# A change to a kernel

A Trainium2 kernel in raw Bass. Each change is traced through the code before it is run; then its result is given, and at the end why.

## The inputs

From the reference program:

~~~python
kernel_name = 'mk_sandwich_d4_jaxref_r8_53e42c'
~~~

The reference program's inputs, by name, type and shape:

~~~text
L0_attn_x: float32 [2, 1024, 512]
L0_attn_Wq: float32 [512, 16, 32]
L0_attn_bq: float32 [16, 32]
L0_attn_Wk: float32 [512, 16, 1]
L0_attn_bk: float32 [16, 1]
L0_attn_Wv: float32 [512, 16, 1]
L0_attn_bv: float32 [16, 1]
L0_ffn_gate_w: float32 [1792, 512]
L0_ffn_gate_su: float32 [1792, 4]
L0_ffn_gate_sv: float32 [4, 512]
L0_ffn_up_w: float32 [1792, 512]
L0_ffn_up_su: float32 [1792, 4]
L0_ffn_up_sv: float32 [4, 512]
L0_ffn_down_w: float32 [512, 1792]
L0_ffn_down_su: float32 [512, 4]
L0_ffn_down_sv: float32 [4, 1792]
L1_attn_Wqkv: float32 [512, 544]
L1_attn_Wo: float32 [512, 512]
L1_ffn_sign: float32 [512, 512]
L1_ffn_scale: float32 []
L2_attn_in_proj_w: float32 [10304, 512]
L2_attn_conv_weight: float32 [6144, 4]
L2_attn_conv_bias: float32 [6144]
L2_attn_dt_bias: float32 [64]
L2_attn_A_log: float32 [64]
L2_attn_D: float32 [64]
L2_attn_norm_weight: float32 [4096]
L2_attn_out_proj_w: float32 [512, 4096]
L2_ffn_scaling0: float32 [512]
L2_ffn_scaling2: float32 [512]
L2_ffn_scaling4: float32 [512]
L2_ffn_bias: float32 [512]
L2_ffn_w1_bits: int32 [512, 512]
L2_ffn_w3_bits: int32 [512, 512]
L3_attn_Wqkv: float32 [512, 384]
L3_attn_bqkv: float32 [384]
L3_attn_Wo: float32 [128, 512]
L3_attn_bo: float32 [512]
L3_ffn_gate_qweight: int32 [64, 1376]
L3_ffn_gate_scales: float16 [4, 1376]
L3_ffn_gate_zeros: int32 [4, 172]
L3_ffn_up_qweight: int32 [64, 1376]
L3_ffn_up_scales: float16 [4, 1376]
L3_ffn_up_zeros: int32 [4, 172]
L3_ffn_down_qweight: int32 [172, 512]
L3_ffn_down_scales: float16 [11, 512]
L3_ffn_down_zeros: int32 [11, 64]
~~~

## The kernel

This version passes the check below. Parts that the changes do not touch are left out, as marked.

~~~python
from contextlib import ExitStack, contextmanager
import numpy as np
import concourse.bass as bass
from concourse import mybir
F32 = mybir.dt.float32
F16 = mybir.dt.float16
I32 = mybir.dt.int32
ALU = mybir.AluOpType
ACT = mybir.ActivationFunctionType
AXX = mybir.AxisListType.X
ds = bass.ds
P = 128
TOK = 2048
NT = TOK // P
NB = 2
TPB = NT // NB
# ... lines 17 to 20 left out
KT = C // P
# ... lines 22 to 26 left out
RANK = 4
# ... lines 28 to 49 left out
def loop(eng, n, *tallies):
    outside = [(t.base, t.off) for t, _ in tallies]
# ... lines 52 to 59 left out
def build(nc, A, start=0, stop=8):
    yb = 1 if start == 0 else 0
    ctx = ExitStack()
    with ctx:
# ... lines 64 to 78 left out
        arena = sb("arena", [P, 38100], F32)
        def carve(at, shape, dt):
            n = int(np.prod(shape))
            words = n if dt in (F32, I32) else n // 2
            v = arena[:, at // 4:at // 4 + words]
# ... lines 84 to 248 left out
        for c in range(4):
            for k in range(KT):
                for m, (h_, l_) in enumerate(((gh, gl), (uh, ul))):
# ... lines 252 to 268 left out
        def steps0():
            steps, made = [], 0
            def chunk(n=1):
                nonlocal made
                for _ in range(n):
# ... lines 274 to 308 left out
            for g in range(NG):
# ... lines 310 to 319 left out
                if g + 1 < NG:
                    add(after, 1, ("qkv", g + 1))
                    for q, part in enumerate(ATTN0[1:]):
# ... lines 323 to 335 left out
                chunk(len(chunks))
                steps += [("tile", g, j) for j in range(GT)]
            return steps
        STEPS0 = steps0()
        w1_rk = sem("w1_rk")
        w1_raw = [sem(f"w1_raw{q}") for q in range(RAW1)]
        w1_fac = sem("w1_fac")
        w1_made = sem("w1_made")
        w1_ps = sem("w1_ps")
        w_eff = sem("w_eff")
        w_hi = sem("w_hi")
        w_lo = sem("w_lo")
        gate_ready = sem("gate_ready")
        up_ready = sem("up_ready")
        silu_ok = sem("silu_ok")
        hid_ok = sem("hid_ok")
        hid_hi = sem("hid_hi")
        hid_lo = sem("hid_lo")
        H2, D2 = 32, 16
        QR = 3 * D2
        HALF = 64
        a2_qs = carve(0, [H2 // 2, TPB * P], F16)
        a2_p = carve(65536, [8, 4 * P], F32)
        a2_wh = carve(122880, [KT, 544], F16)
        a2_wl = carve(127232, [KT, 544], F16)
        a2_oh = carve(90624, [KT, C], F16)
        a2_ol = carve(94720, [KT, C], F16)
        a2_qh = carve(98816, [KT, GW], F16)
        a2_ql = carve(102912, [KT, GW], F16)
        a2_ks = [carve(107008, [TPB * P], F16), carve(133664, [TPB * P], F16)]
        a2_kh = carve(109056, [TPB * P], F16)
        a2_kl = carve(111104, [TPB * P], F16)
        VW = 32
        a2_v = [carve(119072, [TPB, VW], F32), carve(135712, [TPB, VW], F32)]
        a2_mx = carve(90112, [2, 2, H2], F32)
        a2_z = carve(120096, [P], F16)
        a2_p2 = carve(81920, [4, 4 * P], F32)
        a2_ps = [a2_p[:, 0:4], a2_p[:, 4:8], a2_p2]
        a2_ac = [carve(120352, [4 * P], F32), carve(131584, [4 * P], F32)]
        a2_ar = carve(113696, [H2, D2], F32)
        a2_ah = carve(115744, [KT, P], F16)
        a2_al = carve(116768, [KT, P], F16)
        a2_mt = carve(117920, [P], F16)
        a2_rd = carve(118176, [H2], F32)
        a2_cm = carve(32768, [2, 3, P], F16)
        a2_raw = carve(131584, [2, 544], F32)
        a2_rwo = carve(65536, [KT, C], F32)
        a2_in = sem("a2_in")
        a2_whi = sem("a2_whi")
        a2_wlo = sem("a2_wlo")
        a2_khi = sem("a2_khi")
        a2_qhi = sem("a2_qhi")
        a2_dma = sem("a2_dma")
        a2_ms = sem("a2_ms")
        a2_md = sem("a2_md")
        a2_mc = sem("a2_mc")
        a2_mrow = sem("a2_mrow")
        a2_s = sem("a2_s")
        a2_e = sem("a2_e")
        a2_pv = sem("a2_pv")
        a2_ev = sem("a2_ev")
        a2_at = sem("a2_at")
        a2_o = sem("a2_o")
        a2_tr = sem("a2_tr")
        a2_thi = sem("a2_thi")
        a2_tlo = sem("a2_tlo")
        WITHIN2 = (4, 6, 8, 10)
        LAST1 = 3
        KDMA, HDMA = 3 * 2, 3 * 8
        QDMA = KDMA + HDMA * 2
        def max_units(t):
            n = (t + 1) * P
            units = []
            for first, w in ((0, min(n, 512)), (512, n - 512)):
                if w > 0:
                    units += [(g * (H2 // 2) + h, 512 // w, first, w) for h in range(0, H2 // 2, 512 // w)
                              for g in range(2)]
            return units
        def masks2(half, part):
            v = a2_cm[half * HALF:(half + 1) * HALF, (half + part) % 2]
# ... lines 416 to 422 stand in the diff
                 ("x_scale", 19), ("x_norm", 20), ("x", 21), ("hi", 22), ("lo", 23))
        LEAD2 = 7
# ... lines 425 to 454 stand in the diff
            return ring, when
        RING2, WHEN2 = plan2()
        AT2 = {piece: r for r, piece in enumerate(RING2)}
        DONE2 = [max(r for r, piece in enumerate(RING2) if piece[:2] == ("max", p)) for p in range(NT)]
        def tails2():
            at, s = {}, 0
            for p in range(NT - 1):
                s = max(first2[p + 1], s + 23 if p else 0)
                for what, j in TAIL2:
                    at.setdefault(s + j, []).append((what, p))
            return at
        TAILS2 = tails2()
        def steps2():
            steps, r, rows, slot3 = [], 0, 0, -1
            for p, (b, t) in enumerate(SEQ2):
                for i in range(units2[p]):
                    now = first2[p] + i
                    if now > max(TAILS2) and slot3 < WITHIN3 and (now - max(TAILS2)) % 4 == 0:
                        steps.append(("ffn", slot3))
                        slot3 += 1
                    if p == 13 and i == 0:
                        steps.append(("ffn_weights", 0))
                    if p >= EARLY4 and i == 0:
                        steps.append(("piece", p - EARLY4))
# ... lines 479 to 485 stand in the diff
                        steps.append(("tile", p))
                    steps.append(("score", p, i))
                    if i % 4 == 2:
                        if i >= 4:
                            steps.append(("value", p, i // 4 - 1))
                            if i // 4 == t + 1:
                                steps.append(("evacuate", p, 0))
                        elif p:
                            steps.append(("value", p - 1, 2 * SEQ2[p - 1][1] + 1))
                            steps.append(("evacuate", p - 1, 1))
                    steps += TAILS2.get(now, [])
            p = NT - 1
            assert max(TAILS2) < first2[NT]
            steps += [("value", p, 2 * SEQ2[p][1] + 1), ("evacuate", p, 1)]
            ahead = [what for what, _ in TAIL2[:8]]
            for n in range(slot3, len(ENTRY3) + 4):
                steps.append(("ffn", n))
                if n in (LAST3 + 1, LAST3 + 2):
                    steps.append(("piece", NT - EARLY4 + n - LAST3 - 1))
                if n == LAST3 + 3:
                    steps.append(("dt_weights", 0))
                for _ in range(2 if n < LAST3 - 2 else len(ahead)):
                    if ahead:
                        steps.append((ahead.pop(0), p))
            return steps
        EARLY4 = NT - 6
        WITHIN3, LAST3 = 7, 12
        ENTRY3 = list(range(LAST3)) + [None] + list(range(LAST3, NT))
        FIRST3 = NT - 1
        def steps3(t):
            steps = []
            has = lambda e: 0 <= e < len(ENTRY3)
            if has(t - 3):
                steps.append(("hi", t - 3))
            steps.append(("stats", t))
            if has(t - 3):
                steps.append(("lo", t - 3))
            if has(t + 1) and ENTRY3[t + 1] is not None:
                steps.append(("y", t + 1))
            if has(t):
                steps += [("y_scale", t), ("y_norm", t)]
            if has(t - 2):
                steps += [("x_scale", t - 2), ("x_norm", t - 2)]
            if has(t):
                steps.append(("add", t))
            if has(t - 2):
                steps.append(("x_turn", t - 2))
            return steps
        def tile3(e):
            b, t = SEQ2[NT - 1 if ENTRY3[e] is None else ENTRY3[e]]
            return b * TPB + t
        def bank3(e):
            return ps_m if ENTRY3[e] is None else psum[:, e % 2, :]
        STEPS2 = steps2()
        slots2 = [st for st in STEPS2 if st[0] in ("score", "row")]
        SLOT2 = {st: e for e, st in enumerate(slots2)}
        group2 = [first2[p] // 4 for p in range(NT)]
        def paired2():
            left, unit, half = {}, {}, 1
            for what, p, *u in STEPS2:
                if what == "score":
                    half = u[0] % 2
                elif what == "ring" and RING2[p][0] == "max":
                    q, n = RING2[p][1:]
                    rest = left.setdefault(q, list(max_units(SEQ2[q][1])))
                    other = [m for m in rest if m[2] == rest[0][2] and m[0] // (H2 // 2) != half]
                    unit[q, n] = other[0] if other else rest[0]
                    rest.remove(unit[q, n])
                    half = unit[q, n][0] // (H2 // 2)
            return unit
        UNIT2 = paired2()
        s3_raw = carve(122880, [KT, C], F32)
        s3_h = carve(98816, [KT, C], F16)
        s3_l = carve(102912, [KT, C], F16)
        s3_s = carve(122400, [8], F32)
        s3_in = sem("s3_in")
        s3_scale = sem("s3_scale")
        s3_w = sem("s3_w")
        s3_sp = sem("s3_sp")
        s3_eps = sem("s3_eps")
        HS, PS, GS, KC = 64, 64, 8, 4
# ... lines 567 to 628 left out
        m4_wlo = sem("m4_wlo")
# ... lines 630 to 735 left out
        S6 = TPB * P
# ... lines 737 to 750 left out
        a6_ph = carve(57360, [TPB, P], F16)
        a6_pl = carve(59408, [TPB, P], F16)
# ... lines 753 to 788 left out
        def sp_l0_attn(sp):
# ... lines 790 to 792 left out
            row = lambda n, w: A[n].rearrange("a b -> (a b)").rearrange("(o n) -> o n", o=1).broadcast_to([P, w])
            sp.dma_start(b0q.rearrange("p d h -> p (d h)"), row("L0_attn_bq", C)).then_inc(a0_in, 16)
            sp.dma_start(b0[:, D0:2 * D0], row("L0_attn_bk", D0)).then_inc(a0_in, 16)
            sp.dma_start(b0[:, 2 * D0:], row("L0_attn_bv", D0)).then_inc(a0_in, 16)
        def sp_l0(sp):
            load_x(sp, 0)
            sp.wait_ge(w1_made, 2)
            for m, (wide, narrow) in enumerate((("gate_suT", "gate_sv"), ("up_suT", "up_sv"), ("down_sv", "down_suT"))):
                for part in range(3):
                    rows = slice(32 * part + RANK * m, 32 * part + RANK * (m + 1))
                    sp.dma_start(fac_w[rows, :], A[wide]).then_inc(w1_fac, 16)
                    sp.dma_start(fac_n[rows, m, :], A[narrow]).then_inc(w1_fac, 16)
            for i, (m, k, cols, _, _) in enumerate(chunks):
# ... lines 806 to 914 left out
        def rank(pe, i):
            m, k, cols, _, _ = chunks[i]
# ... lines 917 to 1053 left out
                elif what == "maxima":
                    dve.wait_ge(a0_ex, n + 1)
                    nc.vector.tensor_tensor(pv0, lg0, qkv0[:, :, 2 * D0:].unsqueeze(2).broadcast_to([P, GT, D0, D0]),
                                            ALU.mult)
                    ch.mark(nc.vector.tensor_reduce(sm0, lg0, AXX, ALU.add))
                elif what == "weights":
                    ch.wait(ch())
                    nc.vector.reciprocal(sm0, sm0)
                    ch.link(nc.vector.tensor_reduce(o0, pv0, AXX, ALU.add))
                    ch.link(nc.vector.tensor_tensor(o0, o0, sm0, ALU.mult))
                    ch.link(nc.vector.tensor_reduce(sc0[:, 0, :], o0, AXX, ALU.add))
                    ch.mark(nc.vector.tensor_scalar(sc0[:, 0, :], sc0[:, 0, :], 1.0 / D0, None, ALU.mult))
                elif what == "means":
                    ch.wait(ch())
                    ch.link(nc.vector.tensor_tensor(o0, o0, sc0[:, 0, :].unsqueeze(2).broadcast_to([P, GT, D0]),
                                                    ALU.subtract))
                    ch.link(nc.vector.tensor_tensor(sq0, o0, o0, ALU.mult))
                    ch.link(nc.vector.tensor_reduce(sc0[:, 3, :], sq0, AXX, ALU.add))
                    nc.vector.tensor_scalar(sc0[:, 1, :], sc0[:, 3, :], 1.0 / D0, float(EPS), ALU.mult,
                                            ALU.add).then_inc(a0_var, 1)
                elif what == "add":
                    dve.wait_ge(a0_var, 2 * n + 2)
                    ch.link(nc.vector.tensor_tensor(o0, o0, sc0[:, 2, :].unsqueeze(2).broadcast_to([P, GT, D0]), ALU.mult))
                    for j in range(GT):
                        xv = x[:, n * GT + j, :].rearrange("p (d h) -> p d h", h=H0)
                        v = nc.vector.tensor_tensor(xv, xv, o0[:, j, :].unsqueeze(2).broadcast_to([P, D0, H0]), ALU.add)
                    v.then_inc(x_sd0, 1)
                elif what == "up":
                    g, f = n, f[0]
                    i = g * F0 + f
                    dve.wait_ge(up_ready, i + 1)
                    dve.wait_ge(silu_ok, i + 1)
                    if f >= 2:
                        dve.wait_ge(hid_lo, i - 1)
                    nc.vector.scalar_tensor_tensor(out=hd1[:, f % 2, :], in0=ps_g[:, 2 * (f % 2) + 1, :], scalar=ACTS / WS,
                                                   in1=sg1[:, f % 2, :], op0=ALU.mult, op1=ALU.mult).then_inc(hid_ok, 1)
                    if f:
                        dve_l0_low(dve, g, f - 1)
                    if g == 1 and f in WITHIN2:
                        k = WITHIN2.index(f)
                        dve.wait_ge(a2_whi, k + 1)
                        nc.vector.scalar_tensor_tensor(out=a2_wl[:, k, :], in0=a2_raw[:, k % 2, :], scalar=WS,
                                                       in1=a2_wh[:, k, :], op0=ALU.mult, op1=ALU.subtract).then_inc(a2_wlo, 1)
                elif what == "hidden":
                    dve_l0_low(dve, n, F0 - 1)
                elif what == "carry":
                    Tail.dve_lo(dve, entry0("tail", n * GT + GT - 1), n * GT + GT - 1)
                elif what == "tile":
                    j = f[0]
                    i = n * GT + j
                    e = entry0("tail", i)
                    Tail.dve_y_stats(dve, ch, i, j, y_psum(j))
                    Tail.dve_y_scale(dve, ch, i, j)
                    Tail.dve_add(dve, i, i, j)
                    Tail.dve_x(dve, ch, i, e, i, j)
                    if j:
                        Tail.dve_lo(dve, e - 1, i - 1)
        def dve_l0_low(dve, g, f):
            dve.wait_ge(hid_hi, g * F0 + f + 1)
            nc.vector.tensor_tensor(hid_l[:, f, :], hd1[:, f % 2, :], hid_h[:, f, :], ALU.subtract).then_inc(hid_lo, 1)
        def sp_l1_attn(sp):
            sp.wait_ge(w_lo, len(chunks))
            for k in range(KT):
                if k >= 2:
                    sp.wait_ge(a2_wlo, k - 1)
                sp.dma_start(a2_raw[:, k % 2, :], A["L1_attn_Wqkv"][k * P:(k + 1) * P, :]).then_inc(a2_in, 16)
            arena_free(sp, 2)
            sp.dma_start(a2_rwo, A["L1_attn_Wo"].rearrange("(k p) n -> p k n", p=P)).then_inc(a2_in, 16)
            for half in range(2):
                sp.dma_start(a2_qs[row_group(half, QR, 2)], A["alibi_q"][half]).then_inc(a2_in, 16)
                for b in range(NB):
                    sp.dma_start(a2_ks[b][row_group(half, QR, 3)], A["alibi_k"]).then_inc(a2_in, 16)
            sp.dma_start(a2_cm, A["masks"]).then_inc(a2_in, 16)
            held = []
            for what, p, *u in STEPS2:
                if what == "ring":
                    piece = RING2[p]
                    if piece == ("kp", 1, 1):
                        k_rows(sp, p, 1)
                    elif piece == ("qp", 0, 1, KT - 1):
# ... lines 1134 to 1145 stand in the diff
                        sp.dma_start(s3_s[:, 0:1], A["L1_ffn_scale"].broadcast_to([P, 1])).then_inc(s3_scale, 16)
                    sp.wait_ge(a2_e, SLOT2[what, p] + 3)
                    t = SEQ2[p][1]
                    sp.dma_start(a2_qs[QR + 2:HALF + QR + 3:HALF, :, t * P:(t + 1) * P], a2_mt[0:H2]).then_inc(a2_mrow, 16)
                    if held:
                        q_rows(sp, held.pop(), 1)
        def k_rows(eng, r, b):
            eng.wait_ge(a2_md, r + 3)
            for rep, src in enumerate((a2_kh, a2_kl, a2_kh)):
                for half in range(2):
                    eng.dma_start(a2_ks[b][row_group(half, rep * D2, D2)], src[0:D2]).then_inc(a2_dma, 16)
        def q_rows(eng, r, gg, heads=range(8)):
            eng.wait_ge(a2_md, r + 3)
            for h in heads:
                for rep, src in enumerate((a2_qh, a2_qh, a2_ql)):
                    eng.dma_start(a2_qs[row_group(h // 4, rep * D2, D2), h % 4:H2 // 2:4, gg * GW:(gg + 1) * GW],
                                 src[h * D2:(h + 1) * D2]).then_inc(a2_dma, 16)
        def pool_l1_attn(pool):
            s = 2 - start
            pool.wait_ge(consts_ok, 5)
            for what, p, *u in STEPS2:
                if what == "y_sd":
                    q = p % 2
                    pool.wait_ge(y_mv, p + (NT * (s - yb) + 1))
                    nc.gpsimd.tensor_tensor(rs[:, 0, q, 0:1], sd[:, 0, q:q + 1], epsc[:, 4:5], ALU.pow).then_inc(y_sd, 1)
                elif what == "x_sd":
                    q = p % 2
                    pool.wait_ge(x_mv, p + (NT * (s + 1) + 1))
                    nc.gpsimd.tensor_tensor(rs[:, 1, q, 0:1], sd[:, 1, q:q + 1], epsc[:, 4:5], ALU.pow).then_inc(x_sd, 1)
                elif what == "ffn":
                    pool_l1_ffn(pool, p)
        def pe_l1_attn(pe):
            s = 2 - start
            pe.wait_ge(a2_wlo, KT)
            pe.wait_ge(xt_ok, NT * s + TPB)
            def key_unit(out, b, gg):
                cols = slice(b * (TPB * P) + gg * GW, b * (TPB * P) + (gg + 1) * GW)
                for k in range(KT):
                    last = three(pe, out[0:D2, :], a2_wh[:, k, C:C + D2], a2_wl[:, k, C:C + D2],
                                 xt_hi[:, k, cols], xt_lo[:, k, cols], k == 0, k == KT - 1)
                return last
            def value_unit(out, b):
                for t in range(TPB):
                    tok = slice(b * (TPB * P) + t * P, b * (TPB * P) + (t + 1) * P)
                    for k in range(KT):
                        last = three(pe, out[:, t * D2:(t + 1) * D2], xt_hi[:, k, tok], xt_lo[:, k, tok],
                                     a2_wh[:, k, C + D2:], a2_wl[:, k, C + D2:], k == 0, k == KT - 1)
                return last
            def query_unit(out, b, gg, f):
                cols = slice(b * (TPB * P) + gg * GW, b * (TPB * P) + (gg + 1) * GW)
                fc = slice(f * P, (f + 1) * P)
                for k in range(KT):
                    last = three(pe, out, a2_wh[:, k, fc], a2_wl[:, k, fc], xt_hi[:, k, cols], xt_lo[:, k, cols],
                                 k == 0, k == KT - 1)
                return last
            def max_unit(out, p, u):
                b, t = SEQ2[p]
                if u == 0 and p == 0:
                    pe.wait_ge(a2_in, 16 * 12)
                if u == 0 and t in (0, 4):
                    pe.wait_ge(a2_dma, 16 * (b * QDMA + (KDMA + HDMA if t == 0 else QDMA)))
                h0, heads, c, w = UNIT2[p, u]
                half = h0 // (H2 // 2)
                rows = row_group(half, 0, QR + 2)
                diag = c + w == (t + 1) * P
                if diag:
                    by_head = out.rearrange("p (a w) -> p a w", w=512 // heads)
                    for part in range(2):
                        unit, above, below = masks2(half, part)
                        n = P - part * HALF
                        nc.tensor.matmul(by_head[:, :, w - n:w], unit,
                                         above[:, P - n:].unsqueeze(1).broadcast_to([HALF, heads, n]),
                                         start=(part == 0), stop=False, skip_group_check=True)
                for a in range(heads):
                    last = nc.tensor.matmul(out[:, a * w:(a + 1) * w], a2_qs[rows, h0 % (H2 // 2) + a, t * P:(t + 1) * P],
                                            a2_ks[b][rows, c:c + w], start=not diag, stop=True, skip_group_check=True)
                return last
            def score_unit(p, i):
                b, t = SEQ2[p]
                k, h4 = i // 4 % (t + 1), i // 4 // (t + 1) * 4 + i % 4
                e = SLOT2["score", p, i]
                pe.wait_ge(a2_e, max(e, 2))
                out = psum[:, 3 + e % 3, :]
                rows = row_group(h4 % 2, 0, QR + 3)
                last = nc.tensor.matmul(out, a2_ks[b][rows, k * P:(k + 1) * P],
                                        a2_qs[rows, h4 // 2 * 4:h4 // 2 * 4 + 4, t * P:(t + 1) * P], start=True,
                                        stop=(k < t), skip_group_check=(k == t))
                if k == t:
                    for part in range(2):
                        unit, above, below = masks2(h4 % 2, part)
                        n = HALF + part * HALF
                        last = nc.tensor.matmul(out.rearrange("p (h q) -> p h q", h=4)[:, :, 0:n], unit,
# ... lines 1238 to 1240 left out
            def value_units(p, g):
                b, t = SEQ2[p]
                pe.wait_ge(a2_e, SLOT2["score", p, 4 * g + 3] + 3)
# ... lines 1244 to 1248 left out
            for what, p, *u in STEPS2:
                if what == "ring":
                    kind, *piece = RING2[p]
# ... lines 1252 to 1255 left out
                    if RING2[p] == ("kp", 1, 0):
                        pe.wait_ge(xt_ok, NT * (s + 1))
                    make = {"kp": key_unit, "vp": value_unit, "qp": query_unit, "max": max_unit}[kind]
                    make(psum[:, p % 3, :], *piece).then_inc(a2_ms, 1)
                elif what == "row":
                    e = SLOT2[what, p]
                    pe.wait_ge(a2_e, max(e, 2))
                    if SEQ2[p][1] > 3:
                        pe.wait_ge(a2_mc, sum(t > 3 for _, t in SEQ2[:p + 1]))
                    else:
                        pe.wait_ge(a2_md, DONE2[p] + 3)
# ... lines 1267 to 1270 left out
                elif what == "score":
                    score_unit(p, *u)
                elif what == "value":
                    b, t = SEQ2[p]
                    if p == b * TPB and u[0] == 0:
                        pe.wait_ge(a2_md, AT2["vp", b] + 3)
# ... lines 1277 to 1314 left out
        def act_l1_attn(act):
            s = 2 - start
            act.sem_inc(a2_e, 2)
            for what, p, *u in STEPS2:
                if what == "ring" and p == LAST1:
                    Tail.act_hi(act, NT * (s + 1) - 1, NT - 1)
                if what == "ring" and RING2[p] == ("vp", 0):
                    q_rows(act, AT2["qp", 0, 0, KT - 1], 0, range(6, 8))
                    k_rows(act, AT2["kp", 0, 1], 0)
                    act.wait_ge(a2_in, 16 * 12)
                    nc.scalar.activation(a2_oh, a2_rwo, ACT.Copy, scale=WS).then_inc(a2_whi, 1)
                if what == "ring":
                    kind, *piece = RING2[p]
                    bank = psum[:, p % 3, :]
                    if kind == "kp":
                        b, gg = piece
# ... lines 1331 to 1335 left out
                    elif kind == "qp":
                        b, gg, f = piece
# ... lines 1338 to 1341 left out
                elif what == "row":
# ... lines 1343 to 1347 left out
                elif what == "score":
# ... lines 1349 to 1356 left out
                elif what == "evacuate":
                    half, t = u[0], SEQ2[p][1]
# ... lines 1359 to 1368 left out
                elif what == "x_norm":
                    b, t = SEQ2[p]
                    Tail.act_x_norm(act, p + NT * (s + 1), b * TPB + t, p)
                elif what == "hi":
                    b, t = SEQ2[p]
                    act.wait_ge(x_tr, p + (NT * (s + 1) + 1))
                    nc.scalar.activation(xt_hi[:, :, ds((b * TPB + t) * P, P)], ps_m.rearrange("p (k c) -> p k c", k=KT),
# ... lines 1376 to 1378 left out
                elif what == "piece":
# ... lines 1380 to 1384 left out
        def dve_l1_attn(dve, ch):
# ... lines 1386 to 1393 left out
            for what, p, *u in STEPS2:
                if what == "ring" and p == LAST1:
                    Tail.dve_lo(dve, NT * (s + 1) - 1, NT - 1)
                if what == "ring":
                    kind, *piece = RING2[p]
                    bank = psum[:, p % 3, :]
                    if kind == "max":
                        q, unit = piece
                        h0, heads, c, w = UNIT2[q, unit]
# ... lines 1403 to 1406 left out
                    elif kind == "vp":
                        dve.wait_ge(a2_ms, p + 1)
                        nc.vector.tensor_scalar(a2_v[piece[0]][:, :, 0:D2],
                                                bank[:, 0:TPB * D2].rearrange("p (t d) -> p t d", t=TPB), 1.0 / WS, None,
                                                ALU.mult).then_inc(a2_md, 1)
                        if piece[0] == 0:
# ... lines 1413 to 1415 left out
                    elif kind == "kp":
                        kps += 1
                        dve.wait_ge(a2_khi, kps)
                        w = slice(piece[1] * GW, (piece[1] + 1) * GW)
# ... lines 1420 to 1422 left out
                    else:
                        qps += 1
                        dve.wait_ge(a2_qhi, qps)
                        f = piece[2]
                        nc.vector.scalar_tensor_tensor(out=a2_ql[:, f, :], in0=bank, scalar=0.25 / WS, in1=a2_qh[:, f, :],
                                                       op0=ALU.mult, op1=ALU.subtract).then_inc(a2_md, 1)
                elif what == "row" and SEQ2[p][1] > 3:
                    dve.wait_ge(a2_md, DONE2[p] + 3)
# ... lines 1431 to 1458 left out
                elif what == "add":
                    i, q = SEQ2[p][0] * TPB + SEQ2[p][1], p % 2
# ... lines 1461 to 1472 left out
                elif what == "lo":
                    i = SEQ2[p][0] * TPB + SEQ2[p][1]
# ... lines 1475 to 1479 left out
                elif what == "piece":
# ... lines 1481 to 1630 left out
        def sp_piece(sp, i):
            q = FIRST4[i]
            wi = A["m4_wi"].rearrange("g q p n -> p (g q) n")
            sp.dma_start(m4_raw[:, i // 7:i // 7 + 1, 0:SW], wi[:, q:q + 1, :]).then_inc(m4_ri[i // 7], 16)
        def sp_l2_attn(sp):
            sp.wait_ge(a2_at, 2 * NT)
            sp.wait_ge(m4_wlo, 6 + 2)
            for i in (6, 7):
                sp_piece(sp, i)
            row = lambda n: A[n].rearrange("(o n) -> o n", o=1).broadcast_to([P, HS])
            sp.dma_start(m4_dr, A["m4_dt"]).then_inc(m4_cin, 16)
            sp.dma_start(m4_db, row("L2_attn_dt_bias")).then_inc(m4_cin, 16)
            sp.dma_start(m4_na, row("L2_attn_A_log")).then_inc(m4_cin, 16)
# ... lines 1644 to 1648 left out
            def fetch(q, src, at, w):
                sp.dma_start(m4_raw[:, q % 2:q % 2 + 1, 0:w], src[:, ds(at, 1), :]).then_inc(m4_ri[q % 2], 16)
# ... lines 1651 to 1654 left out
            def group(gi):
                for q in range(KT):
                    sp.wait_ge(m4_wlo, gi * QS + (QI + q + 1))
                    fetch(q, wo, gi * KT + q, C)
                if not is_last(gi):
                    sp.wait_ge(m4_nwk, gi + 1)
                    sp.dma_start(m4_pn.unsqueeze(1), A["m4_par"][:, ds(gi + 1, 1), :]).then_inc(m4_pi, 16)
                    for q in range(QI):
                        sp.wait_ge(m4_wlo, gi * QS + (QS + q + 1))
# ... lines 1664 to 1684 left out
        def dve_piece(dve, gi, j):
# ... lines 1686 to 1691 left out
            nc.vector.scalar_tensor_tensor(out=m4_wl[:, wc[0], wc[1]], in0=raw, scalar=w, in1=m4_wh[:, wc[0], wc[1]],
                                           op0=ALU.mult, op1=ALU.subtract).then_inc(m4_wlo, 1)
# ... lines 1694 to 1698 left out
        def dve_first_piece(dve, i):
            q = FIRST4[i]
            if i == 0:
                dve.sem_inc(m4_wlo, 2)
            dve.wait_ge(m4_whi, i + 1)
            w = slice(q // KT * SW, (q // KT + 1) * SW)
            nc.vector.scalar_tensor_tensor(out=m4_wl[:, q % KT, w], in0=m4_raw[:, i // 7, :], scalar=WS,
                                           in1=m4_wh[:, q % KT, w], op0=ALU.mult, op1=ALU.subtract).then_inc(m4_wlo, 1)
# ... lines 1707 to 1995 left out
        def stepped(dve, gi, j):
# ... lines 1997 to 2000 left out
            for q, d in enumerate((m4_dtp, m4_dt2)):
# ... lines 2002 to 2182 left out
        def in_proj(pe, gi, x, q):
            if x == 0 and q == 0:
                pe.wait_ge(m4_wlo, gi * QS + ((QI if isinstance(gi, int) and gi == 0 else KT) + 2))
            if x == 0 and q == 5:
                pe.wait_ge(m4_wlo, gi * QS + (QI + 2))
# ... lines 2188 to 2193 left out
        def decay_sums(pe, gi):
            pe.wait_ge(m4_fk, decay_task(gi) + 1)
            for n, a in enumerate((m4_ah, m4_al)):
# ... lines 2197 to 2255 left out
        def out_proj(pe, gi, j, after=None):
# ... lines 2257 to 2264 left out
            if j == 0:
                pe.wait_ge(m4_wlo, gi * QS + (QS + 2))
# ... lines 2267 to 2272 left out
        def late_steps():
# ... lines 2274 to 2285 left out
            def weights(n):
                for _ in range(n):
# ... lines 2288 to 2384 left out
        def sp_late(sp):
            sp.wait_ge(m4_ok, GS * CG + 1)
            row = lambda n, a, w: A[n][a:a + w].rearrange("(o n) -> o n", o=1).broadcast_to([P, w])
# ... lines 2388 to 2391 left out
            sp.dma_start(s5_s4, row("L2_ffn_scaling4", 0, C)).then_inc(s5_in, 16)
            sp.dma_start(s5_b, row("L2_ffn_bias", 0, C)).then_inc(s5_in, 16)
# ... lines 2394 to 2396 left out
            sp.dma_start(a6_bo, row("L3_attn_bo", 0, C)).then_inc(a6_in, 16)
# ... lines 2398 to 2406 left out
        def pool_late(pool, ch):
            less = {}
            pool.wait_ge(x_back, 32)
            for what, u, *f in STEPS5:
# ... lines 2411 to 2423 left out
                elif what == "w_part":
# ... lines 2425 to 2433 left out
                    else:
                        rows, view, high, low = part7(u)
# ... lines 2436 to 2455 left out
        def act_late(act):
            for what, u, *f in STEPS5:
# ... lines 2458 to 2502 left out
                elif what == "w_open":
# ... lines 2504 to 2506 left out
                    rows, view, _, _ = part7(u)
# ... lines 2508 to 2665 left out
        def pe_late(pe):
            pe.wait_ge(m4_ok, GS * CG + 1)
            for what, u, *f in STEPS5:
# ... lines 2669 to 2731 left out
                elif what == "scores":
                    b, tok = u // TPB, slice(u * P, (u + 1) * P)
# ... lines 2734 to 2745 left out
                elif what == "turn":
# ... lines 2747 to 2749 left out
                    for k in range(TPB):
# ... lines 2751 to 2753 left out
                elif what == "value":
                    b = u // TPB
                    pe.wait_ge(a6_tlo, u + 1)
                    for k in range(TPB):
                        last = three(pe, psum[:, pair(u), 0:P], a6_vh[:, b * TPB + k, :], a6_vl[:, b * TPB + k, :],
                                     a6_ph[:, k, :], a6_pl[:, k, :], k == 0, k == TPB - 1)
# ... lines 2760 to 2785 left out
        def loads7(i):
            return sum(KT if m < 2 else 1 for m, c, rows in pieces7[i % 2:i + 1:2])
        def zeros_in7(i):
            return sum(16 if m < 2 else 32 for m, c, rows in pieces7[i % 2:i + 1:2])
        def part7(i):
            m, c, rows = pieces7[i]
            n = rows * 8
            if m < 2:
                at, w = blocks7[c]
                return n, (lambda t: t[:, 0:KT * w].rearrange("p (k n) -> p k n", k=KT)), (g7, u7)[m][:, :, at:at + w], None
            return n, (lambda t: t[0:n, 0:C]), d7h[0:n, c, :], d7l[0:n, c, :]
        def sp_l3_ffn(sp):
# ... lines 2798 to 2800 left out
            for i, (m, c, rows) in enumerate(pieces7):
# ... lines 2802 to 2804 left out
                if m < 2:
                    at, w = blocks7[c]
                    for k in range(KT):
                        src = qw[16 * k:16 * k + 16, at:at + w].unsqueeze(1).broadcast_to([16, 8, w])
                        sp.dma_start(q7[:, i % 2, k * w:(k + 1) * w], src).then_inc(q7_in[i % 2], 16)
                else:
                    src = qw[16 * c:16 * c + rows, :].unsqueeze(1).broadcast_to([rows, 8, C])
                    sp.dma_start(q7[0:rows * 8, i % 2, 0:C], src).then_inc(q7_in[i % 2], 16)
                if i >= 2:
                    sp.wait_ge(w_eff, W7 + i - 1)
                if m < 2:
                    zs = zeros7_gu[m * KT:(m + 1) * KT, at // 2:(at + w) // 2].unsqueeze(0).broadcast_to([P, KT, w // 2])
# ... lines 2817 to 2844 left out
        def pe_l3_ffn(pe):
# ... lines 2846 to 2859 left out
            for n in range(N7):
# ... lines 2861 to 2866 left out
                for m, (mat, ready) in enumerate(((g7, gate_ready), (u7, up_ready))):
# ... lines 2868 to 2924 left out
        def dve_l3_ffn(dve, ch):
# ... lines 2926 to 2955 left out
            def piece(i):
# ... lines 2957 to 2966 left out
            for n in range(N7 + 2):
# ... lines 2968 to 2983 left out
                if n in BESIDE7:
                    piece(BESIDE7[n])
# ... lines 2986 to 3017 left out
        def _(sp):
# ... lines 3019 to 3029 left out
        def _(pool):
# ... lines 3031 to 3042 left out
        def _(pe):
# ... lines 3044 to 3053 left out
        def _(act):
# ... lines 3055 to 3065 left out
        def _(dve):
# ... lines 3067 to 3126 left out
def lay_out(i):
    t = lambda a: np.ascontiguousarray(np.asarray(a).T)
    cols = lambda a: np.ascontiguousarray(np.asarray(a).reshape(-1, P).T)
    return {
# ... lines 3131 to 3139 left out
        **{f"L3_ffn_{m}_{w}": i[f"L3_ffn_{m}_{w}"] for m in ("gate", "up", "down")
# ... lines 3141 to 3149 left out
def kernel(**inputs):
# ... lines 3151 to 3154 left out
    A = {k: nc.dram_tensor(k, a.shape, mybir.dt.from_np(a.dtype), kind="ExternalInput").ap()
         for k, a in arrays.items()}
    A["out"] = nc.dram_tensor("out", (2, 1024, 512), F32, kind="ExternalOutput").ap()
    build(nc, A)
    return run_bass_kernel_spmd(nc, [arrays], core_ids=[0]).results[0]["out"]
~~~

## The check

Each version is built for the chip and then run in the instruction-level simulator with its race detector on. The run must end, and the outputs must be finite and agree with the reference within bounds. A version can fail by a data race, a semaphore race, a deadlock, NaN or inf, wrong values, a read of memory that it has not written, or a refusal by the build. The simulator fills memory that was never written with NaN and refuses most reads of bytes that still belong to an earlier tile. The race detector takes semaphore waits and drains, with what follows from them, as order. Queue order serves between TensorE's matmuls and transposes, except in the row-tile case below; on another engine it does not order a compute instruction's write after an earlier compute instruction's read, whatever the distance. It also counts as data races, when nothing orders them, two engines on one PSUM bank and 32-partition quadrant, reads included; two matmuls from different row tiles of one tiling mode into one bank and quadrant; and two Pool instructions in which different Q7 cores both read or both write the same 16 partitions, the cores being counted from each operand's start partition. A wait on an engine's compute instruction covers its earlier compute instructions. Most reads of SBUF or PSUM bytes last written under another tensor's name are refused, padding included.

## Change 1, to the kernel above

~~~diff
--- before.py
+++ after.py
@@ -416,7 +416,7 @@
             return v[:, 0, :], v[:, 1, :], v[:, 2, :]
         def row_group(half, first, n):
             return slice(half * HALF + first, half * HALF + first + n)
-        SEQ2 = [(0, t) for t in range(TPB)] + [(1, t) for t in (0, 3, 1, 4, 2, 5, 6, 7)]
+        SEQ2 = [(0, t) for t in range(TPB)] + [(1, t) for t in (0, 3, 2, 1, 4, 5, 6, 7)]
         POS2 = {b * TPB + t: p for p, (b, t) in enumerate(SEQ2)}
         TAIL2 = (("heads0", 1), ("o0", 2), ("heads1", 4), ("o1", 5), ("turn", 7), ("turn_hi", 8), ("turn_lo", 9),
                  ("project", 11), ("y_stats", 13), ("y_sd", 14), ("y_scale", 15), ("y_norm", 16), ("add", 17), ("x_sd", 18),
@@ -425,30 +425,29 @@
         units2 = [8 * (t + 1) for _, t in SEQ2]
         first2 = [sum(units2[:p]) for p in range(NT + 1)]
         def plan2():
-            ring, when = [], []
-            def feed(p, at):
-                us = max_units(SEQ2[p][1])
-                for u in range(len(us)):
-                    ring.append(("max", p, u))
-                    when.append(at(u, len(us)))
-            for piece in [("qp", 0, 0, f) for f in range(KT)] + [("kp", 0, 0), ("kp", 0, 1), ("vp", 0)]:
-                ring.append(piece)
-                when.append(-1)
-            feed(0, lambda u, n: -1)
-            for p in range(NT - 1):
-                b, t = SEQ2[p]
-                start, n = first2[p] - LEAD2, units2[p]
-                if p == TPB - 1:
-                    pieces = [("kp", 1, 0), ("kp", 1, 1)] + [("qp", 1, 0, f) for f in range(KT)] + [("vp", 1)]
-                    for i, piece in enumerate(pieces):
-                        ring.append(piece)
-                        when.append(first2[p] + 3 * i)
-                    start, n = start + n - 8, 8
-                if (b, t) in ((0, 1), (1, 3)):
-                    for f in range(KT):
-                        ring.append(("qp", b, 1, f))
-                        when.append(first2[p] + 2 * f)
-                feed(p + 1, lambda u, m: start + (u + 1) * n / m)
+            ring = []
+            def feed(units, start, n):
+                for i, unit in enumerate(units):
+                    ring.append((start + (i + 1) * n / len(units), unit))
+            of_tile = lambda p: [("max", p, u) for u in range(len(max_units(SEQ2[p][1])))]
+            for piece in [("qp", 0, 0, f) for f in range(KT)] + [("kp", 0, 0), ("kp", 0, 1), ("vp", 0)] + of_tile(0):
+                ring.append((-1, piece))
+            for f in range(KT):
+                ring.append((first2[1] + 2 * f, ("qp", 0, 1, f)))
+            for p in range(TPB - 1):
+                feed(of_tile(p + 1), first2[p] - LEAD2, units2[p])
+            for i, piece in enumerate([("kp", 1, 0), ("kp", 1, 1)] + [("qp", 1, 0, f) for f in range(KT)]):
+                ring.append((first2[TPB - 2] + 6 * i, piece))
+            last = TPB - 1
+            ring.append((first2[last] + 3, ("vp", 1)))
+            feed(of_tile(last + 1) + of_tile(last + 2) + of_tile(last + 3), first2[last] - LEAD2, units2[last])
+            for f in range(KT):
+                ring.append((first2[last + 1] + f, ("qp", 1, 1, f)))
+            feed(of_tile(last + 4), first2[last + 1] - LEAD2, 4 * LEAD2)
+            far = [unit for p in range(last + 5, NT) for unit in of_tile(p)]
+            feed(far, first2[last + 1] + 3 * LEAD2, first2[NT - 1] - first2[last + 1] - 4 * LEAD2)
+            ring.sort(key=lambda entry: entry[0])
+            when, ring = [at for at, _ in ring], [unit for _, unit in ring]
             for r in range(len(ring) - 2, -1, -1):
                 if ring[r][0] == "max":
                     when[r] = min(when[r], when[r + 1] - 1 / 1.6 if ring[r + 1][0] == "max" else when[r])
@@ -479,7 +478,7 @@
                     while r < len(RING2) and (WHEN2[r] <= now or RING2[r] == ("max", p, RING2[r][-1])):
                         steps.append(("ring", r))
                         r += 1
-                    while rows < NT and DONE2[rows] < r and (rows <= p or now >= first2[p + 1] - LEAD2 + 1):
+                    while rows < NT and DONE2[rows] < r and (rows <= p or DONE2[rows] + 3 < r):
                         steps.append(("row", rows))
                         rows += 1
                     if i == 0:
@@ -1134,12 +1133,13 @@
                         held.append(p)
                     elif piece[0] == "qp" and piece[3] == KT - 1:
                         q_rows(sp, p, piece[2], range(8) if piece[1] else range(6))
+                elif what == "score" and p + 1 >= EARLY4 and u[0] == units2[p] - LEAD2:
+                    if p + 1 < NT:
+                        if p + 1 > EARLY4:
+                            sp.wait_ge(m4_wlo, p + 1 - EARLY4 + 2)
+                        sp_piece(sp, p + 1 - EARLY4)
                 elif what == "row":
-                    if p >= EARLY4:
-                        if p > EARLY4:
-                            sp.wait_ge(m4_wlo, p - EARLY4 + 2)
-                        sp_piece(sp, p - EARLY4)
-                    if p == 11:
+                    if p == 12:
                         sp.wait_ge(a2_md, AT2["qp", 1, 1, KT - 1] + 3)
                         sp.wait_ge(a2_dma, 16 * 2 * QDMA)
                         sp.dma_start(s3_raw, A["L1_ffn_sign"].rearrange("(k p) n -> p k n", p=P)).then_inc(s3_in, 16)
~~~

### Trace

1. The diff, hunk by hunk.
   - `SEQ2`: batch 1 becomes t = 0,3,2,1,4,5,6,7. This alters `units2`, `first2` and the a2_qs column order.
   - `plan2`: the ring was appended in order. Now it holds (time, unit) pairs sorted by time. This alters `RING2`, `WHEN2`, `AT2`, `DONE2`, and the PSUM banks `psum[:, p % 3, :]`.
   - `steps2`: the early-row condition becomes `DONE2[rows] + 3 < r`.
   - SP: `sp_piece` moves from the "row" step to a "score" step. The s3_raw load moves from row 11 to row 12.

2. Numbers. `units2` = 8(t+1), so first2 = 0, 8, 24, 48, 80, 120, 168, 224, 288, 296, 328, 352, 368, 408, 456, 512, 576. `max_units` gives 8 units for t=0, 16 for t=1 (w=256, two heads, two groups), 32 for t=2 and t=3, 40 for t=4, 48 for t=5, 64 for t=6 and t=7.

3. Batch 1 end of the ring. kp(1,0), kp(1,1) stand at 168 and 174, and qp(1,0,f) at 180 to 198. The maxima of tiles 8, 9, 10 run from 217 to 281. Does max(8,0) find its queries and keys? `max_unit` waits a2_dma for 16*(54+30), which counts kp(1) with 6 transfers and qp(1,0) with 24. Both are issued earlier in the ring, so this closes.

4. qp(1,1,f) stands at 288 to 291 and overwrites a2_qs columns 512 to 1023. The last batch 0 reader is tile 7, whose scores are slots 224 to 287. SP's `q_rows` waits a2_md at r+3, and those increments follow ring matmuls that PE issued after those scores. PE completes matmuls in program order per the Trainium skill's TensorE page. Tile 11 (t=1) reads only columns 128 to 255. Tile 12 starts near 309.9 with t=4 and waits a2_dma for 16*108. This closes.

5. s3_raw at bytes 122880 to 131072 overlays a2_wh and most of a2_wl. The last readers are vp(1) at 227 and qp(1,1,3) at 291. The load waits a2_md for `AT2["qp", 1, 1, KT - 1] + 3`. Tile 12's maxima end near 345, so row 12 comes before the ffn_weights step at 408. No harm is visible.

6. `sp_piece`. EARLY4 is 10, so p = 9..14 give pieces 0..5 at u = units2[p]-7, for example 25 at p=9. The piece steps of ACT and DVE stand at the start of tiles 10..15. Piece i waits m4_wlo at i+2, and DVE gives 2 up front plus one per piece, so the previous piece is finished. No cycle shows.

7. Front of the ring, batch 0. The initial pieces are appended with time -1: qp(0,0,0..3), kp(0,0), kp(0,1), vp(0), then max(0,0..7). The first trip of `for p in range(TPB - 1): feed(of_tile(p + 1), first2[p] - LEAD2, units2[p])` has start = 0 - 7 = -7 and n = 8 over 16 units. The times are -7 + (i+1)*0.5: -6.5, -6.0, ... For i=10 this is -1.5, for i=11 it is -1.0.

8. Does anything clamp these before `ring.sort(key=lambda entry: entry[0])`? Nothing does. The sort is ascending and stable, so max(1,0) to max(1,10) take ring indices 0 to 10, and qp(0,0,0) falls to index 11. The unit at exactly -1.0 stays behind the initial ones. The old code had the same negative times, but appended the pieces in order and never sorted, so there they were harmless. The loop after the sort only changes `when`, not the order.

9. Middle trip for comparison: p=3 feeds tile 4 from 41 to 73, and qp(0,1,f) stands at 8 to 14. That part of the ring is ordered. SP issues the held `q_rows` at the following row, and max(4,0) waits for a2_dma 16*54. Only the front is out of order.

10. PE at ring 0. Before the loop it waits `a2_wlo` at KT and `xt_ok`. Then it runs `max_unit(out, 1, 0)`. Its two waits are `if u == 0 and p == 0: pe.wait_ge(a2_in, 16 * 12)` and `if u == 0 and t in (0, 4): pe.wait_ge(a2_dma, ...)`. With p=1 and t=1 neither is taken. The unit reads `a2_cm` through `masks2`, `a2_qs[rows, ..., 128:256]` and `a2_ks[0][rows, 0:256]`.

11. Who writes those bytes? SP writes the alibi rows by `sp.dma_start(a2_qs[row_group(half, QR, 2)], ...)` and `a2_ks[b][row_group(half, QR, 3)]`, and the masks by `sp.dma_start(a2_cm, A["masks"])`, each incrementing a2_in. They come after the four weight loads, the Wo load and `arena_free`. The a2_wlo wait shows only that the four weight loads landed. 4 + 1 + 2*(1+2) + 1 = 12 transfers, and only the wait for 16*12 covers the last eight. PE reaches that wait at max(0,0), ring index 18. The query and key rows are written still later, from qp(0,0,*) and kp(0,*), which now stand behind these reads.

12. Could lines 1252 to 1255 hold a closing wait? They are left out. In the passing code the a2_in wait for these inputs stands inside `max_unit` under p == 0, and query data cannot exist before qp(0,0,*) has run on PE, which is at index 11 or later. A wait for that data ahead of ring 0 would block PE itself. So the order cannot be right in any case.

13. Does this stall instead? PE, ACT and DVE walk the same `STEPS2`, and a2_md and a2_ms count by ring index. DVE can reduce max(1,0) once a2_ms reaches 1. No printed wait makes a cycle, so the run goes on into unordered reads. The bytes lie in `arena`, the same tensor name. Whether they were written before cannot be told for every part.

14. Weighing. The certain fault is the sorted front: PE reads a2_cm, a2_qs and a2_ks with nothing ordering those reads against SP's DMA writes. The detector should report a data race. Stale or unwritten bytes in the query and key rows are a second possible face of the same fault, and wrong maxima a third. The forecast is a data race between PE's matmul of tile 1 and the a2_in loads.

Verdict before the run: it fails with a data race (chance of passing: 4 in 100).

### Result

The version failed with a data race.

~~~text
RaceCondition: Single-core race (core 0)
WRITE(arena) without proper synchronization with prior op READ(arena) which is PE instruction #2445, but this WRITE is only synchronized with PE instructions through #2438. The current op is SDMA packets on HWDGE queue of SP (qSPDynamicHW) engines 0,1 (#79 on engine 0).
Prior Instruction I-6086 :  PE Matmult out=[dt.float32@psum_set:[[4096, 128], [1, 256]]] in=[dt.float16@arena_set+53504:[[76200, 50], [1, 256]], dt.float16@arena_set+128:[[76200, 50], [1, 128]]] start_tensor_calc=False stop_tensor_calc=True tile_size=(64, 128) tile_position=(0, 0) 
Current Instruction I-179 :  SP DMACopy out=[dt.float16@arena_set+3657600:[[76200, 2], [1, 16384]]] in=[dt.float16@alibi_q_set:[[16384, 2], [1, 16384]]] queue=qSPDynamicHW mode=Copy oob_is_err=True cce_op=AluOpType.bypass single_packet=False ant_dge_precooked=True  update:S[a2_in]+=16
~~~

## Trying a fix

Steps 8, 10 and 11 found it: PE #2445 reads `arena_set+128` (tile 1 of `a2_qs`) and `+53504` (`a2_ks[0]`), while SP's `alibi_q` write, starting at partition 3657600/76200 = 48 = `QR`, is ordered only through PE #2438. The opening pieces must sort before -6.5.

~~~diff
--- before.py
+++ after.py
@@ -432,5 +432,5 @@
             of_tile = lambda p: [("max", p, u) for u in range(len(max_units(SEQ2[p][1])))]
             for piece in [("qp", 0, 0, f) for f in range(KT)] + [("kp", 0, 0), ("kp", 0, 1), ("vp", 0)] + of_tile(0):
-                ring.append((-1, piece))
+                ring.append((-LEAD2, piece))
             for f in range(KT):
                 ring.append((first2[1] + 2 * f, ("qp", 0, 1, f)))
~~~

At -7 the fifteen opening entries sort ahead of tile 1, whose first unit is -6.5, so `max(0,0)` again takes both waits first. New risk: spacing back from 7.5 by 0.625 puts `max(2,0)` at about 0, ahead of row 0, and `a2_mx` likely alternates between two tiles. A left-out wait on row 0 would hold DVE without stopping PE. The moved `sp_piece` loads also rest on unseen placement. A pass is likelier than not. Chance of passing: 66 in 100.

The patched version failed with a data race.

~~~text
RaceCondition: Single-core race (core 0)
WRITE(arena) without proper synchronization with prior op READ(arena) which is PE instruction #2730, but this WRITE is only synchronized with PE instructions through #2729.
Prior Instruction I-6406 :  PE Matmult wait:S[a2_md]>=17 out=[dt.float32@psum_set+1536:[[4096, 32], [1, 128]]] in=[dt.float32@ident_set:[[128, 128], [1, 128]], dt.float32@arena_set+22528:[[38100, 128], [1, 32]]] start_tensor_calc=True stop_tensor_calc=True is_transpose=True tile_size=(128, 32) tile_position=(0, 0)  update:S[a2_s]++1
Current Instruction I-28152 : DVE TensorReduce wait:S[a2_ms]>=32 out=[dt.float32@arena_set+22528:[[38100, 128], [1, 1]]] in=[dt.float32@psum_set+512:[[4096, 128], [384, 1], [1, 384]]] op=AluOpType.max axis=AxisListType.X  update:S[a2_md]++1
~~~

### A second try, on top of the first

The first fault is gone; one that it hid now shows. DVE's TensorReduce writes `arena_set+22528`, byte 90112, tile parity 0 of `a2_mx`. Its `a2_ms` wait for 32 makes it ring entry 31: seven pieces, 8 and 16 maxima, then `max(2,0)`. PE #2730 is row 0's transpose, waiting `a2_md` for 17 = `DONE2[0]` + 3. The change interleaves tile 2 with the qp pieces, so 7.5 - 12*0.625 = 0 puts `max(2,0)` at slot 0, where `steps2` empties the ring before adding row 0. DVE is then ordered through #2729 only. The old ring kept the qp pieces ahead. A tile's maxima must follow the row two tiles back: PE's queue and `a2_ms` then order the overwrite. Holding the ring there covers every tile.

~~~diff
--- before.py
+++ after.py
@@ -476,5 +476,6 @@
                     if p >= EARLY4 and i == 0:
                         steps.append(("piece", p - EARLY4))
-                    while r < len(RING2) and (WHEN2[r] <= now or RING2[r] == ("max", p, RING2[r][-1])):
+                    while r < len(RING2) and (RING2[r][0] != "max" or RING2[r][1] < rows + 2) and (
+                            WHEN2[r] <= now or RING2[r] == ("max", p, RING2[r][-1])):
                         steps.append(("ring", r))
                         r += 1
~~~

Slot 0 now stops at ring index 31, row 0 is added, and `max(2,0)` follows at slot 1, so its `a2_ms` count implies row 0's transpose. The hold cannot stick: the tile between has at least eight units, so `DONE2[rows] + 3 < r` admits the row in the same slot. Later tiles already come after their rows. What remains is the earlier `sp_piece`, the early rows 8 to 10 and waits in left-out lines. Chance of passing: 76 in 100.

The patched version passed the check.

The pass confirms both repairs together: the opening pieces sort first, and each tile's maxima wait for the row two tiles back. They cure both faults; the version was not run on a chip. The hold moves `max(2,0)` from slot 0 to slot 1. Adding rows inside the ring loop would be another place to mend. The first try already put `max(2,0)` ahead of row 0 and rested on lines left out for what might hold DVE; the second message shows that no wait orders the overwrite after row 0's transpose.

## Why change 1 failed

The deciding rule is the check's: semaphore waits and drains, with what follows from them, give order, and queue order also serves between TensorE's matmuls and transposes, except between two matmuls from different row tiles of one tiling mode into one bank and quadrant. Before the change, append order kept the initial pieces and tile 0 first, so `max(0,0)` took the `a2_in` wait on behalf of tile 1, which has none of its own. A chip would be harmed: by the code, tile 1's queries and keys are produced by PE work standing later in its own stream, so these maxima read wrong bytes. The effect on the output was not run.

The second fault follows the same rule for a reused buffer. DVE's wait on a matmul's count covers PE's earlier instructions and none of its later ones, so a row transpose that PE reaches after that matmul does not hold the overwrite back. With the row step first, the wait DVE already has covers the transpose, and no new semaphore is needed.

The trace in hindsight. The forecast was right for the first race. Steps 7 and 8 decided it, with step 11 naming the loads; the eleven early units, ring index 18 for `max(0,0)` and the twelve transfers recount correctly. Step 1 is false in "the a2_qs column order": columns are addressed by `t * P`, so `SEQ2` changes the order in which the tiles come and not where their columns lie. Step 6 is too wide in "Piece i waits m4_wlo at i+2": piece 0 takes no such wait, since the wait stands under `if p + 1 > EARLY4`. Step 9 is false in "Only the front is out of order": the pieces of qp(0,1,f) now stand among tile 2's maxima, and that let the second race through. Step 12 touches left-out lines but closes on the printed order, since the queries cannot exist before PE's own later units. The result settles step 13's doubt whether the run would stall first: it reached the race. The s3_raw and `sp_piece` lines stayed unchanged in the patched version, which passed, though it also holds the ring for the rows.

To carry over. When a schedule kept in append order becomes one sorted by time, compute the first keys, negative lead times included, and check that the unit carrying the once-only wait still comes before every unit that relies on it, or that such a unit has a wait of its own. Check as well that each unit that reuses a buffer still comes after the step that reads the old contents, or that its writer waits for that read in another way.
